# A change to a kernel

A Trainium2 kernel in raw Bass. Each change is traced through the code before it is run; then its result is given, and at the end why.

## The inputs

From the reference program:

~~~python
kernel_name = 'mk_seq_preln_d1_jaxref_r8_d7b363'
_drawn_inputs = setup_inputs
def setup_inputs(seed: int=0):
    np.random.seed(seed)
    _w = jnp.asarray
    def _L0_attn_setup():
        import jax, jax.numpy as jnp
        import numpy as np
        NUM_HEADS = 16
        DIM = 128
        key = jax.random.key(seed)
        kx, kwq, kbq, kwk, kbk = jax.random.split(key, 5)
        B, N, C = (2, 256, DIM)
        s = 1.0 / np.sqrt(C)
        return {'x': jax.random.normal(kx, (B, N, C), dtype=jnp.float32), 'Wq': jax.random.normal(kwq, (C, C), dtype=jnp.float32) * s, 'bq': jax.random.normal(kbq, (C,), dtype=jnp.float32) * 0.01, 'Wk': jax.random.normal(kwk, (C, C), dtype=jnp.float32) * s, 'bk': jax.random.normal(kbk, (C,), dtype=jnp.float32) * 0.01}
    _L0_attn_in = _L0_attn_setup()
    def _L0_ffn_setup():
        import jax, jax.numpy as jnp
        import numpy as np
        D_MODEL = 128
        N_EXPERTS = 8
        TOP_K = 2
        FFN_HIDDEN = 4 * D_MODEL
        key = jax.random.key(seed)
        ks = jax.random.split(key, 6)
        def xavier(k, shape):
            fan_in, fan_out = (shape[-2], shape[-1])
            lim = jnp.sqrt(6.0 / (fan_in + fan_out))
            return jax.random.uniform(k, shape, jnp.float32, -lim, lim)
        x = jax.random.normal(ks[0], (4, 256, D_MODEL), jnp.float32)
        w_gate = xavier(ks[1], (N_EXPERTS, D_MODEL))
        W1 = xavier(ks[2], (N_EXPERTS, D_MODEL, FFN_HIDDEN))
        b1 = jnp.zeros((N_EXPERTS, FFN_HIDDEN), jnp.float32)
        W2 = xavier(ks[3], (N_EXPERTS, FFN_HIDDEN, D_MODEL))
        b2 = jnp.zeros((N_EXPERTS, D_MODEL), jnp.float32)
        return {'x': x, 'w_gate': w_gate, 'W1': W1, 'b1': b1, 'W2': W2, 'b2': b2}
    _L0_ffn_in = _L0_ffn_setup()
    _d = {'L0_attn_x': _L0_attn_in['x'], 'L0_attn_Wq': _L0_attn_in['Wq'], 'L0_attn_bq': _L0_attn_in['bq'], 'L0_attn_Wk': _L0_attn_in['Wk'], 'L0_attn_bk': _L0_attn_in['bk'], 'L0_ffn_w_gate': _L0_ffn_in['w_gate'], 'L0_ffn_W1': _L0_ffn_in['W1'], 'L0_ffn_b1': _L0_ffn_in['b1'], 'L0_ffn_W2': _L0_ffn_in['W2'], 'L0_ffn_b2': _L0_ffn_in['b2']}
    _x0 = _d['L0_attn_x']
    _d['L0_attn_x'] = jax.random.normal(jax.random.fold_in(jax.random.key(seed), 1), (4, 512, 128), dtype=_x0.dtype)
    del _x0
    return _d
def setup_inputs(seed=0):
    import zlib
    import numpy as np
    out = dict(_drawn_inputs(seed))
    spreads = {'L0_ffn_b1': (0.0, 0.1), 'L0_ffn_b2': (0.0, 0.1)}
    factors = {'L0_attn_bq': 37.686, 'L0_attn_bk': 3.684}
    for name, (base, spread) in spreads.items():
        noise = np.random.default_rng([zlib.crc32(name.encode()), seed]).standard_normal(out[name].shape)
        drawn = base * np.exp(spread * noise) if base else spread * noise
        out[name] = jnp.asarray(drawn.astype(out[name].dtype))
    for name, factor in factors.items():
        out[name] = (out[name] * factor).astype(out[name].dtype)
    return out
~~~

## The kernel

This version passes the check below.

~~~python
from contextlib import ExitStack
import numpy as np
import concourse.bass as bass
from concourse import mybir
ALU = mybir.AluOpType
ACT = mybir.ActivationFunctionType
AX = mybir.AxisListType
F32 = mybir.dt.float32
F16 = mybir.dt.float16
U32 = mybir.dt.uint32
P = 128
WSCALE = 64.0
EPS = 1e-5
def preln_attention_moe(nc, x, wq, bq, wk, bk, w_gate, W1, b1, W2, b2, out):
    B, N, C = x.shape
    H, Dh = 16, C // 16
    E, _, F = W1.shape
    T = N // P
    G = H // 4
    HC = F // P
    RING = 8
    U = E * HC
    SCALE = float(C) ** -0.5
    assert C == P and Dh == 8 and N == 512
    with ExitStack() as ctx:
        def sb(name, shape, dt):
            return ctx.enter_context(nc.sbuf_tensor(name, shape, dt))
        def psum(name, shape, dt):
            return ctx.enter_context(nc.psum_tensor(name, shape, dt))
        def sem(name):
            return ctx.enter_context(nc.semaphore(name))
        ident = sb("ident", [P, P], F32)
        ident16 = sb("ident16", [P, P], F16)
        iota8 = sb("iota8", [P, E], F32)
        iota8i = sb("iota8i", [P, E], mybir.dt.int32)
        neg_half = sb("neg_half", [P, T], F32)
        pick = sb("pick", [2 * E, E, P], F16)
        wqk = sb("wqk", [P, 2 * C], F32)
        bqk = sb("bqk", [P, 2 * C], F32)
        rows = sb("rows", [P, P], F32)
        cols = sb("cols", [P, U + 2 * E], F32)
        b2s = sb("b2s", [P, E], F32)
        wf = sb("wf", [P, 2, U * P], F32)
        wh = sb("wh", [P, 2, U * P], F16)
        wl = sb("wl", [P, 2, U * P], F16)
        xt = sb("xt", [P, 2, T, C], F32)
        stats = sb("stats", [P, 2, T, 6], F32)
        mv = sb("mv", [P, 2, T, 2], F32)
        ve = sb("ve", [P, 2, T], F32)
        rstd = sb("rstd", [P, 2, T], F32)
        xn = sb("xn", [P, 2, T, C], F32)
        xT = sb("xT", [P, N], F32)
        qkf = sb("qkf", [P, T, 2 * C], F32)
        q_aug = sb("q_aug", [P, T, H, 32], F16)
        k_aug = sb("k_aug", [P, T, H, 32], F16)
        v_aug = sb("v_aug", [P, T, H, 32], F32)
        qT0 = sb("qT0", [P, G, N], F16)
        qT1 = sb("qT1", [P, 2, N], F16)
        kT = sb("kT", [P, G, N], F16)
        kTm = sb("kTm", [P, G, 4, N], F16)
        probs = sb("probs", [P, 4, 2, N], F32)
        avs = sb("avs", [P, 2, N], F32)
        rden = sb("rden", [P, 2, T, 4], F32)
        att = sb("att", [P, T, C], F32)
        x1 = sb("x1", [P, T, C], F32)
        x2f = sb("x2f", [P, N], F32)
        x2h = sb("x2h", [P, N], F16)
        x2l = sb("x2l", [P, N], F16)
        nl1 = sb("nl1", [P, T], F32)
        lsh = sb("lsh", [P, T, E], F32)
        gexp = sb("gexp", [P, T, E], F32)
        gsum = sb("gsum", [P, T], F32)
        grec = sb("grec", [P, T], F32)
        gate = sb("gate", [P, T, E], F32)
        top = sb("top", [P, T, 8], F32)
        topi = sb("topi", [P, T, 8], U32)
        topf = sb("topf", [P, T, 2], F32)
        pickd = sb("pickd", [P, 2, T, E], F32)
        cw = sb("cw", [P, T, E], F32)
        cwhl = sb("cwhl", [P, T, 2, E], F16)
        cwT = sb("cwT", [2 * E, N], F16)
        hf = sb("hf", [P, 4, N], F32)
        hh = sb("hh", [P, RING, N], F16)
        hl = sb("hl", [P, RING, N], F16)
        x1_prev = sb("x1_prev", [P, T, C], F32)
        ytmp = sb("ytmp", [P, 2, N], F32)
        accT = sb("accT", [P, N], F32)
        res = sb("res", [P, T, C], F32)
        cwb = wf[:, 0, :].rearrange("p (e n) -> p e n", e=E)
        SM = [psum(f"SM{i}", [P, N], F32) for i in range(2)]
        ST = psum("ST", [P, 2, 2, N], F32)
        AV = psum("AV", [P, N], F32)
        MISC = psum("MISC", [P, N], F32)
        MISC16 = MISC[:, :].bitcast(F16)
        SM16 = [s[:, :].bitcast(F16) for s in SM]
        UP = [ST[:, 0, i, :] for i in range(2)]
        Y = [ST[:, 1, i, :] for i in range(2)]
        s_const = sem("s_const")
        s_w = sem("s_w")
        s_rows = sem("s_rows")
        s_wf = [sem("s_w1"), sem("s_w2")]
        s_rowsT = sem("s_rowsT")
        s_cols = sem("s_cols")
        s_b2s = sem("s_b2s")
        s_wfs = sem("s_wfs")
        s_wh = sem("s_wh")
        s_wl = sem("s_wl")
        x_in = sem("x_in")
        ln_ve = [sem("ln1_ve"), sem("ln2_ve")]
        ln_rstd = [sem("ln1_rstd"), sem("ln2_rstd")]
        ln_done = [sem("ln1_done"), sem("ln2_done")]
        xT_full = sem("xT_full")
        xT_done = sem("xT_done")
        qk_full = sem("qk_full")
        qk_done = sem("qk_done")
        aug_hi = sem("aug_hi")
        aug_lo = sem("aug_lo")
        s_aug0 = sem("s_aug0")
        s_kTm = sem("s_kTm")
        kT_full = sem("kT_full")
        kT_done = sem("kT_done")
        qT_full = sem("qT_full")
        qT_done = sem("qT_done")
        km_in = [sem("km01_in"), sem("km23_in")]
        sm_full = sem("sm_full")
        sm_max = sem("sm_max")
        qr_full = sem("qr_full")
        qr_done = sem("qr_done")
        st_full = sem("st_full")
        exp_done = sem("exp_done")
        av_step = sem("av_step")
        av_done = sem("av_done")
        ot_full = sem("ot_full")
        ot_used = sem("ot_used")
        x1_done = sem("x1_done")
        x2_full = sem("x2_full")
        x2_done = sem("x2_done")
        x2l_done = sem("x2l_done")
        lg_full = sem("lg_full")
        lg_shift = sem("lg_shift")
        gexp_done = sem("gexp_done")
        cw_done = sem("cw_done")
        cwT_full = sem("cwT_full")
        cwT_done = sem("cwT_done")
        cwb_full = sem("cwb_full")
        cwb_done = sem("cwb_done")
        up_full = sem("up_full")
        gelu_done = sem("gelu_done")
        hh_done = sem("hh_done")
        hl_done = sem("hl_done")
        down_done = sem("down_done")
        comb_done = sem("comb_done")
        acc_done = sem("acc_done")
        fT_full = sem("fT_full")
        res_done = sem("res_done")
        x1p_done = sem("x1p_done")
        out_dma = sem("out_dma")
        dve_chain = sem("dve_chain")
        pool_chain = sem("pool_chain")
        SLOTS = 4 * G + 2
        SM_N = 4 * H
        PAIRS = G * 4 * 2
        LAG_DN = 4
        DEFER = 2 * HC
        QR = [-1, 3, 7, 11]
        def lead(b):
            return 16 if b == 0 else 32
        def sm_of_slot(b, s):
            if b == 0:
                starts = [16, 21, 26, 32] + list(range(36, SM_N + 1, 4))
            else:
                starts = list(range(32, SM_N, 3)) + [SM_N]
            starts += [SM_N] * (SLOTS + 1)
            return list(range(starts[s], min(starts[s + 1], SM_N)))
        SM_FROM = 3
        def sm_of_unit(u):
            starts = [0]
            while len(starts) <= U:
                u_ = len(starts) - 1
                starts.append(min(starts[-1] + (0 if u_ < SM_FROM else 2 if u_ % 2 and 11 <= u_ < 25 else 1), 32))
            return list(range(starts[u], starts[u + 1])) if u < U else []
        def steps(b):
            return max(U, units_down(b) + LAG_DN)
        def units_down(b):
            return U if b == B - 1 else U - DEFER
        def ot_slot(g):
            return 4 * g + 6 if g < G - 1 else SLOTS - 1
        block = ctx.enter_context(nc.Block())
        @block.sync
        def _(sp):
            sp.dma_start(xt[:, 0, :, :], x[0].rearrange("(t p) c -> p t c", p=P)).then_inc(x_in, 16)
            sp.dma_start(wqk[:, 0:C], wq).then_inc(s_w, 16)
            sp.dma_start(wqk[:, C:2 * C], wk).then_inc(s_w, 16)
            sp.dma_start(bqk[:, 0:C], bq.partition_broadcast(P)).then_inc(s_w, 16)
            sp.dma_start(bqk[:, C:2 * C], bk.partition_broadcast(P)).then_inc(s_w, 16)
            sp.dma_start(wf[:, 0, :].rearrange("p (e h) -> p e h", e=E), W1.rearrange("e d h -> d e h")).then_inc(s_wf[0], 16)
            sp.dma_start(rows[0:U, :], b1.rearrange("e (c h) -> (e c) h", h=P)).then_inc(s_rows, 16)
            sp.dma_start(rows[U:U + E, :], w_gate).then_inc(s_rows, 16)
            sp.dma_start(rows[U + E:U + 2 * E, :], b2).then_inc(s_rows, 16)
            sp.dma_start(wf[:, 1, :].rearrange("p (e c d) -> p e c d", e=E, c=HC),
                         W2.rearrange("e (c p) d -> p e c d", p=P)).then_inc(s_wf[1], 16)
            for b in range(B):
                if b == 0:
                    sp.wait_ge(s_kTm, 1)
                for n in range(2):
                    sp.wait_ge(kT_done, 2 * b + n + 1)
                    gs = slice(2 * n, 2 * n + 2)
                    for j in range(4):
                        sp.dma_start(kTm[32 * j:32 * j + 32, gs, j, :], kT[32 * j:32 * j + 32, gs, :]).then_inc(km_in[n], 16)
                if b >= 2:
                    sp.wait_ge(res_done, b - 1)
                    sp.dma_start(out[b - 2].rearrange("(t p) c -> p t c", p=P), res[:, :, :]).then_inc(out_dma, 16)
                if b + 1 < B:
                    if b >= 1:
                        sp.wait_ge(x1_done, G * b)
                    sp.dma_start(xt[:, (b + 1) % 2, :, :], x[b + 1].rearrange("(t p) c -> p t c", p=P)).then_inc(x_in, 16)
            sp.wait_ge(res_done, B - 1)
            sp.dma_start(out[B - 2].rearrange("(t p) c -> p t c", p=P), res[:, :, :]).then_inc(out_dma, 16)
            sp.wait_ge(res_done, B)
            sp.dma_start(out[B - 1].rearrange("(t p) c -> p t c", p=P), res[:, :, :]).then_inc(out_dma, 16)
            sp.wait_ge(out_dma, 16 * B)
        @block.gpsimd
        def _(pool):
            chain = [0]
            def link(ins):
                chain[0] += 1
                ins.then_inc(pool_chain, 1)
                pool.wait_ge(pool_chain, chain[0])
            def inv_sqrt(b, ln):
                pool.wait_ge(ln_ve[ln], b + 1)
                pool.tensor_tensor(rstd[:, ln, :], ve[:, ln, :], neg_half[:, :], ALU.pow).then_inc(ln_rstd[ln], 1)
            link(pool.memset(ident[:, :], 0.0))
            pool.memset(neg_half[:, :], -0.5).then_inc(s_const, 1)
            pool.affine_select(out=ident[:, :], in_=ident[:, :], compare_op=ALU.not_equal, fill=1.0,
                               base=0, pattern=[[-1, P]], channel_multiplier=1).then_inc(s_const, 1)
            pool.wait_ge(s_const, 2)
            pool.tensor_copy(ident16[:, :], ident[:, :]).then_inc(s_const, 1)
            inv_sqrt(0, 0)
            pool.memset(kTm[:, :, :, :], 0.0).then_inc(s_kTm, 1)
            pool.iota(iota8i[:, :], pattern=[[1, E]], base=0, channel_multiplier=0).then_inc(s_const, 1)
            link(pool.memset(pick[:, :, :], 0.0))
            for half in range(2):
                link(pool.affine_select(out=pick[:, :, :], in_=pick[:, :, :], compare_op=ALU.not_equal, fill=1.0,
                                        base=-half * E, pattern=[[-1, E], [0, P]], channel_multiplier=1))
            for n in range(2):
                pool.wait_ge(s_wh, n + 1)
                pool.tensor_tensor(wl[:, n, :], wf[:, n, :], wh[:, n, :], ALU.subtract).then_inc(s_wl, 1)
            def add_expert(b, e):
                pool.wait_ge(comb_done, E * b + e + 1)
                if e >= 2:
                    pool.wait_ge(acc_done, (E - 1) * b + e - 1)
                pool.tensor_tensor(accT[:, :], accT[:, :], ytmp[:, e % 2, :], ALU.add).then_inc(acc_done, 1)
            for b in range(B):
                if b + 1 < B:
                    inv_sqrt(b + 1, 0)
                inv_sqrt(b, 1)
                if b >= 1:
                    add_expert(b - 1, E - 2)
                for u in range(U):
                    v = b * U + u
                    pool.wait_ge(gelu_done, v + 1)
                    pool.wait_ge(hh_done, v + 1)
                    if v >= RING:
                        pool.wait_ge(down_done, v - RING + 1)
                    pool.tensor_tensor(hl[:, u % RING, :], hf[:, u % 4, :], hh[:, u % RING, :],
                                       ALU.subtract).then_inc(hl_done, 1)
                    if b >= 1 and u == 1:
                        add_expert(b - 1, E - 1)
                    w = u - LAG_DN - 2
                    if w >= 0 and w % HC == HC - 1 and w >= HC:
                        add_expert(b, w // HC)
                for e in range((U - LAG_DN - 2) // HC, units_down(b) // HC):
                    add_expert(b, e)
                if b + 1 < B:
                    pool.wait_ge(x1_done, G * (b + 1))
                    pool.tensor_copy(x1_prev[:, :, :], x1[:, :, :]).then_inc(x1p_done, 1)
        @block.scalar
        def _(act):
            qv = qkf[:, :, 0:C].rearrange("p t (h d) -> p t h d", d=Dh)
            kv = qkf[:, :, C:2 * C].rearrange("p t (h d) -> p t h d", d=Dh)
            def hi_part(b, n):
                act.wait_ge(qk_done, 2 * (b + 1))
                if b == 0:
                    act.wait_ge(s_aug0, 3)
                dst, src = [(k_aug[:, :, :, 0:8], kv), (k_aug[:, :, :, 8:16], kv), (q_aug[:, :, :, 0:8], qv),
                            (q_aug[:, :, :, 16:24], qv), (v_aug[:, :, :, 0:8], kv)][n]
                act.activation(dst, src, ACT.Copy).then_inc(aug_hi, 1)
            def take_kT(b, n):
                act.wait_ge(kT_full, 2 * b + n + 1)
                act.activation(kT[:, 2 * n:2 * n + 2, :].rearrange("p g n -> p (g n)"), SM16[n],
                               ACT.Copy).then_inc(kT_done, 1)
            def take_qr(b, g):
                act.wait_ge(qr_full, G * b + g + 1)
                act.activation(qT1[:, g % 2, :], MISC16[:, 0:N], ACT.Copy).then_inc(qr_done, 1)
            for n in range(4):
                hi_part(0, n)
            for n in range(2):
                take_kT(0, n)
            hi_part(0, 4)
            for n in range(2):
                act.wait_ge(s_wf[n], 16)
                act.activation(wf[:, n, :], wf[:, n, :], ACT.Copy, scale=WSCALE).then_inc(s_wfs, 1)
                act.wait_ge(s_wfs, n + 1)
                act.activation(wh[:, n, :], wf[:, n, :], ACT.Copy).then_inc(s_wh, 1)
            act.wait_ge(s_rowsT, 1)
            act.activation(cols[:, :], MISC[:, 0:U + 2 * E], ACT.Copy).then_inc(s_cols, 1)
            take_qr(0, 0)
            for b in range(B):
                for s in range(SLOTS):
                    for pr in range(2):
                        if s < 4 * G:
                            n = PAIRS * b + 2 * s + pr
                            act.wait_ge(st_full, n + 1)
                            if n >= 4:
                                act.wait_ge(av_step, (n - 4) // 2 + 1)
                            act.activation(probs[:, n % 4, :, :], ST[:, n % 2, :, :], ACT.Exp, scale=SCALE).then_inc(exp_done, 1)
                        if pr == 0 and s % 4 == 3 and s // 4 + 1 < G:
                            take_qr(b, s // 4 + 1)
                    if s == 4 * G and b + 1 < B:
                        for n in range(2):
                            hi_part(b + 1, n)
                    if s % 4 == 0 and s >= 4:
                        g = s // 4 - 1
                        act.wait_ge(av_step, 4 * (G * b + g + 1))
                        act.activation(avs[:, g % 2, :], AV[:, :], ACT.Copy).then_inc(av_done, 1)
                nxt = b + 1 < B
                if nxt:
                    for n in range(2, 5):
                        hi_part(b + 1, n)
                    for n in range(2):
                        take_kT(b + 1, n)
                act.wait_ge(x2_full, b + 1)
                act.activation(x2h[:, :], MISC[:, :], ACT.Copy).then_inc(x2_done, 1)
                act.activation(x2f[:, :], MISC[:, :], ACT.Copy).then_inc(x2_done, 1)
                act.wait_ge(lg_shift, b + 1)
                act.activation(gexp[:, :, :], lsh[:, :, :], ACT.Exp).then_inc(gexp_done, 1)
                for u in range(U):
                    v = b * U + u
                    act.wait_ge(up_full, v + 1)
                    if v >= 4:
                        act.wait_ge(hl_done, v - 3)
                    act.activation(hf[:, u % 4, :], UP[u % 2], ACT.Gelu, bias=cols[:, u:u + 1],
                                   scale=1.0 / WSCALE).then_inc(gelu_done, 1)
                    e = u - 8
                    if 0 <= e < E:
                        act.wait_ge(cwb_full, E * b + e + 1)
                        if e == 0 and b >= 1:
                            act.wait_ge(comb_done, E * b)
                        act.activation(cwb[:, e, :], MISC[:, :], ACT.Copy, scale=1.0 / WSCALE).then_inc(cwb_done, 1)
                if nxt:
                    take_qr(b + 1, 0)
        @block.vector
        def _(dve):
            chain = [0]
            def link(ins):
                chain[0] += 1
                ins.then_inc(dve_chain, 1)
                dve.wait_ge(dve_chain, chain[0])
            def ln_moments(ln, src):
                for t in range(T):
                    last = dve.bn_stats(stats[:, ln, t, :], src[:, t, :])
                link(last)
                for t in range(T):
                    last = dve.bn_aggr(mv[:, ln, t, :], stats[:, ln, t, :])
                link(last)
                dve.tensor_scalar(ve[:, ln, :], mv[:, ln, :, 1], EPS, None, ALU.add).then_inc(ln_ve[ln], 1)
            def ln_apply(b, ln, src):
                dve.wait_ge(ln_rstd[ln], b + 1)
                for t in range(T):
                    dve.tensor_scalar(xn[:, ln, t, :], src[:, t, :], mv[:, ln, t, 0:1], rstd[:, ln, t:t + 1],
                                      ALU.subtract, ALU.mult).then_inc(ln_done[ln], 1)
            def add_bias(b, n):
                dve.wait_ge(qk_full, 2 * b + n + 1)
                dve.tensor_tensor(qkf[:, 2 * n:2 * n + 2, :], SM[n][:, :].rearrange("p (t c) -> p t c", t=2),
                                  bqk[:, :].unsqueeze(1).broadcast_to([P, 2, 2 * C]), ALU.add).then_inc(qk_done, 1)
            def lo_part(b, n):
                dve.wait_ge(aug_hi, 5 * b + 2 * n + 1)
                dst, hi, c0 = [(k_aug[:, :, :, 16:24], k_aug[:, :, :, 0:8], C),
                               (q_aug[:, :, :, 8:16], q_aug[:, :, :, 0:8], 0)][n]
                dve.tensor_tensor(dst, qkf[:, :, c0:c0 + C].rearrange("p t (h d) -> p t h d", d=Dh), hi,
                                  ALU.subtract).then_inc(aug_lo, 1)
            def take_qT(b, n):
                dve.wait_ge(qT_full, 2 * b + n + 1)
                dve.tensor_copy(qT0[:, 2 * n:2 * n + 2, :].rearrange("p g n -> p (g n)"), SM16[n]).then_inc(qT_done, 1)
            def row_max(b, m):
                dve.wait_ge(sm_full, SM_N * b + m + 1)
                dve.tensor_reduce(q_aug[:, m % 4, m // 4, 24:25], SM[m % 2][:, :], AX.X, ALU.max,
                                  negate=True).then_inc(sm_max, 1)
            def take_xT(b):
                dve.wait_ge(xT_full, b + 1)
                dve.tensor_copy(xT[:, :], SM[0][:, :]).then_inc(xT_done, 1)
            def combine(b, e):
                dve.wait_ge(down_done, b * U + HC * (e + 1))
                dve.wait_ge(cwb_done, E * b + e + 1)
                if b + e == 0:
                    dve.wait_ge(s_b2s, 2)
                if e == 0 and b >= 1:
                    dve.wait_ge(fT_full, b)
                if e >= 3:
                    dve.wait_ge(acc_done, (E - 1) * b + e - 2)
                dst = accT[:, :] if e == 0 else ytmp[:, e % 2, :]
                dve.scalar_tensor_tensor(out=dst, in0=Y[e % 2], scalar=b2s[:, e:e + 1],
                                         in1=cwb[:, e, :], op0=ALU.add, op1=ALU.mult).then_inc(comb_done, 1)
            def finish(b):
                dve.wait_ge(fT_full, b + 1)
                if b >= 1:
                    dve.wait_ge(out_dma, 16 * b)
                if b + 1 < B:
                    dve.wait_ge(x1p_done, b + 1)
                src = x1_prev if b + 1 < B else x1
                dve.tensor_tensor(res[:, :, :], src[:, :, :], MISC[:, :].rearrange("p (t c) -> p t c", t=T),
                                  ALU.add).then_inc(res_done, 1)
            link(dve.memset(q_aug[:, :, :, :].rearrange("p t h r -> p (t h r)").bitcast(U32), 0))
            dve.memset(k_aug[:, :, :, :].rearrange("p t h r -> p (t h r)").bitcast(U32), 0).then_inc(s_aug0, 1)
            dve.wait_ge(x_in, 16)
            ln_moments(0, xt[:, 0, :, :])
            dve.memset(k_aug[:, :, :, 24:25], 1.0).then_inc(s_aug0, 1)
            ln_apply(0, 0, xt[:, 0, :, :])
            take_xT(0)
            link(dve.memset(v_aug[:, :, :, :], 0.0))
            dve.memset(v_aug[:, :, :, 8:9], 1.0).then_inc(s_aug0, 1)
            dve.wait_ge(s_w, 64)
            for n in range(2):
                add_bias(0, n)
            for n in range(2):
                lo_part(0, n)
            for n in range(2):
                take_qT(0, n)
            for m in range(lead(0)):
                row_max(0, m)
            dve.wait_ge(s_const, 4)
            dve.tensor_copy(iota8[:, :], iota8i[:, :]).then_inc(s_b2s, 1)
            dve.wait_ge(s_cols, 1)
            dve.tensor_scalar(b2s[:, :], cols[:, U + E:U + 2 * E], WSCALE, None, ALU.mult).then_inc(s_b2s, 1)
            for b in range(B):
                nxt = b + 1 < B
                for s in range(SLOTS):
                    for m in sm_of_slot(b, s):
                        row_max(b, m)
                    if nxt and s == 11:
                        dve.wait_ge(x_in, 16 * (b + 2))
                        ln_moments(0, xt[:, (b + 1) % 2, :, :])
                    if nxt and s == 12:
                        ln_apply(b + 1, 0, xt[:, (b + 1) % 2, :, :])
                    if nxt and s == 13:
                        take_xT(b + 1)
                    if nxt and s in (15, 16):
                        add_bias(b + 1, s - 15)
                    if nxt and s == 16:
                        lo_part(b + 1, 0)
                    for g in range(G):
                        if s == ot_slot(g):
                            dve.wait_ge(ot_full, G * b + g + 1)
                            ot = MISC[:, :].rearrange("p (t j r) -> p t j r", t=T, r=32)
                            link(dve.reciprocal(rden[:, g % 2, :, :], ot[:, :, :, 8]))
                            cols_g = slice(32 * g, 32 * g + 32)
                            dve.tensor_tensor(att[:, :, cols_g].rearrange("p t (j d) -> p t j d", d=Dh),
                                              ot[:, :, :, 0:8],
                                              rden[:, g % 2, :, :].unsqueeze(3).broadcast_to([P, T, 4, Dh]),
                                              ALU.mult).then_inc(ot_used, 1)
                            dve.wait_ge(ot_used, G * b + g + 1)
                            if b >= 1 and g == 0:
                                dve.wait_ge(x1p_done, b)
                            dve.tensor_tensor(x1[:, :, cols_g], xt[:, b % 2, :, cols_g], att[:, :, cols_g],
                                              ALU.add).then_inc(x1_done, 1)
                dve.wait_ge(x1_done, G * (b + 1))
                ln_moments(1, x1)
                ln_apply(b, 1, x1)
                if nxt:
                    lo_part(b + 1, 1)
                if b >= 1:
                    combine(b - 1, E - 2)
                dve.wait_ge(x2_done, 2 * (b + 1))
                dve.tensor_tensor(x2l[:, :], x2f[:, :], x2h[:, :], ALU.subtract).then_inc(x2l_done, 1)
                dve.wait_ge(lg_full, b + 1)
                lg = MISC[:, 0:T * E].rearrange("p (t e) -> p t e", e=E)
                def per_tile(a):
                    return a.unsqueeze(2).broadcast_to([P, T, E])
                link(dve.tensor_reduce(nl1[:, :], lg, AX.X, ALU.max))
                dve.tensor_tensor(lsh[:, :, :], lg, per_tile(nl1[:, :]), ALU.subtract).then_inc(lg_shift, 1)
                if nxt:
                    for n in range(2):
                        take_qT(b + 1, n)
                for u in range(steps(b) + 1):
                    if u < U:
                        v = b * U + u
                        dve.wait_ge(gelu_done, v + 1)
                        if v >= RING:
                            dve.wait_ge(down_done, v - RING + 1)
                        dve.tensor_copy(hh[:, u % RING, :], hf[:, u % 4, :]).then_inc(hh_done, 1)
                    if u == 0:
                        dve.wait_ge(gexp_done, b + 1)
                        link(dve.tensor_reduce(gsum[:, :], gexp[:, :, :], AX.X, ALU.add))
                        link(dve.reciprocal(grec[:, :], gsum[:, :]))
                        link(dve.tensor_tensor(gate[:, :, :], gexp[:, :, :], per_tile(grec[:, :]), ALU.mult))
                    if u == 1:
                        for t in range(T):
                            last = dve.max(top[:, t, :], gate[:, t, :])
                        link(last)
                        for t in range(T):
                            last = dve.max_index(topi[:, t, :], top[:, t, :], gate[:, t, :])
                        link(last)
                    if u == 2:
                        link(dve.tensor_copy(topf[:, :, :], topi[:, :, 0:2]))
                        for r in range(2):
                            last = dve.tensor_tensor(pickd[:, r, :, :], iota8[:, :].unsqueeze(1).broadcast_to([P, T, E]),
                                                     per_tile(topf[:, :, r]), ALU.is_equal)
                        link(last)
                    if u == 3:
                        link(dve.tensor_tensor(pickd[:, 0, :, :], pickd[:, 0, :, :], pickd[:, 1, :, :], ALU.add))
                        link(dve.tensor_tensor(cw[:, :, :], gate[:, :, :], pickd[:, 0, :, :], ALU.mult))
                        link(dve.tensor_copy(cwhl[:, :, 0, :], cw[:, :, :]))
                        dve.tensor_tensor(cwhl[:, :, 1, :], cw[:, :, :], cwhl[:, :, 0, :], ALU.subtract).then_inc(cw_done, 1)
                    if u == 7:
                        dve.wait_ge(cwT_full, b + 1)
                        dve.tensor_copy(cwT[:, :], MISC16[0:2 * E, 0:N]).then_inc(cwT_done, 1)
                    if b >= 1 and u == 1:
                        combine(b - 1, E - 1)
                    if b >= 1 and u == 5:
                        finish(b - 1)
                    if nxt:
                        for m in sm_of_unit(u):
                            row_max(b + 1, m)
                    w = u - LAG_DN - 1
                    if 0 <= w < units_down(b) and w % HC == HC - 1:
                        combine(b, w // HC)
            finish(B - 1)
        @block.tensor
        def _(pe):
            def turn_x(b):
                for t in range(T):
                    pe.wait_ge(ln_done[0], T * b + t + 1)
                    last = pe.transpose(SM[0][:, P * t:P * t + P], xn[:, 0, t, :], ident[:, :])
                last.then_inc(xT_full, 1)
            def project(b, t):
                pe.wait_ge(xT_done, b + 1)
                mm = pe.matmul(SM[t // 2][:, 256 * (t % 2):256 * (t % 2) + 256], xT[:, P * t:P * t + P],
                               wqk[:, :], start=True, stop=True)
                if t % 2:
                    mm.then_inc(qk_full, 1)
            def turn_k(b, n):
                pe.wait_ge(aug_hi, 5 * b + 2)
                pe.wait_ge(aug_lo, 2 * b + 1)
                for g in (2 * n, 2 * n + 1):
                    for t in range(T):
                        last = pe.transpose(SM16[n][:, N * (g % 2) + P * t:N * (g % 2) + P * t + P],
                                            k_aug[:, t, 4 * g:4 * g + 4, :].rearrange("p h r -> p (h r)"), ident16[:, :])
                last.then_inc(kT_full, 1)
            def turn_q(b, n):
                pe.wait_ge(aug_hi, 5 * b + 4)
                pe.wait_ge(aug_lo, 2 * b + 2)
                pe.wait_ge(kT_done, 2 * b + n + 1)
                for g in (2 * n, 2 * n + 1):
                    for t in range(T):
                        last = pe.transpose(SM16[n][:, N * (g % 2) + P * t:N * (g % 2) + P * t + P],
                                            q_aug[:, t, 4 * g:4 * g + 4, :].rearrange("p h r -> p (h r)"), ident16[:, :])
                last.then_inc(qT_full, 1)
            def score_max(b, m):
                if m % 32 == 0:
                    pe.wait_ge(km_in[m // 32], 64 * (b + 1))
                if m < 2:
                    pe.wait_ge(qT_done, 2 * (b + 1))
                if m >= 2:
                    pe.wait_ge(sm_max, SM_N * b + m - 1)
                h = m // 4
                pe.matmul(SM[m % 2][:, :], qT0[:, h // 4, P * (m % 4):P * (m % 4) + P], kTm[:, h // 4, h % 4, :],
                          start=True, stop=True).then_inc(sm_full, 1)
            def turn_qr(b, g):
                pe.wait_ge(sm_max, SM_N * b + 16 * (g + 1))
                if g >= 2:
                    pe.wait_ge(ot_used, G * b + g - 1)
                if g == 0 and b >= 1:
                    pe.wait_ge(cwb_done, E * b)
                for t in range(T):
                    last = pe.transpose(MISC16[:, P * t:P * t + P],
                                        q_aug[:, t, 4 * g:4 * g + 4, :].rearrange("p h r -> p (h r)"), ident16[:, :])
                last.then_inc(qr_full, 1)
            def score_pair(b, s, pr):
                g, c = s // 4, s % 4
                n = PAIRS * b + 2 * s + pr
                if n >= 2:
                    pe.wait_ge(exp_done, n - 1)
                if s == 0 and b >= 1:
                    pe.wait_ge(comb_done, E * b - DEFER // HC)
                if c == 0:
                    pe.wait_ge(qr_done, G * b + g + 1)
                for k in (2 * pr, 2 * pr + 1):
                    mm = pe.matmul(ST[:, n % 2, k % 2, :], kTm[:, g, k, P * c:P * c + P], qT1[:, g % 2, :],
                                   start=True, stop=True)
                mm.then_inc(st_full, 1)
            def values(b, s):
                g, c = s // 4, s % 4
                if c == 0 and G * b + g >= 1:
                    pe.wait_ge(av_done, G * b + g)
                for j in range(4):
                    pe.wait_ge(exp_done, PAIRS * b + 2 * s + j // 2 + 1)
                    last = pe.matmul(AV[32 * j:32 * j + 32, :], v_aug[:, c, 4 * g + j, :],
                                     probs[:, (2 * s + j // 2) % 4, j % 2, :], start=(c == 0), stop=(c == T - 1))
                last.then_inc(av_step, 1)
            def turn_out(b, g):
                pe.wait_ge(av_done, G * b + g + 1)
                if g >= 1:
                    pe.wait_ge(ot_used, G * b + g)
                if g + 2 <= G:
                    pe.wait_ge(qr_done, G * b + g + 2)
                for t in range(T):
                    last = pe.transpose(MISC[:, P * t:P * t + P], avs[:, g % 2, P * t:P * t + P], ident[:, :])
                last.then_inc(ot_full, 1)
            def turn_sum(b):
                pe.wait_ge(acc_done, (E - 1) * (b + 1))
                if b + 1 < B:
                    pe.wait_ge(lg_shift, b + 2)
                for t in range(T):
                    last = pe.transpose(MISC[:, P * t:P * t + P], accT[:, P * t:P * t + P], ident[:, :])
                last.then_inc(fT_full, 1)
            pe.wait_ge(s_const, 3)
            turn_x(0)
            pe.wait_ge(s_w, 64)
            for t in range(T):
                project(0, t)
            for n in range(2):
                turn_k(0, n)
            for n in range(2):
                turn_q(0, n)
            pe.wait_ge(s_rows, 48)
            pe.transpose(MISC[:, 0:U + 2 * E], rows[0:U + 2 * E, :], ident[0:U + 2 * E, 0:U + 2 * E]).then_inc(s_rowsT, 1)
            for m in range(lead(0)):
                score_max(0, m)
            pe.wait_ge(s_cols, 1)
            turn_qr(0, 0)
            def down(b, w):
                e, c = w // HC, w % HC
                v = b * U + w
                pe.wait_ge(hh_done, v + 1)
                if c == 0 and e >= 2:
                    pe.wait_ge(comb_done, E * b + e - 1)
                ws = slice(P * w, P * w + P)
                pe.matmul(Y[e % 2], wh[:, 1, ws], hh[:, w % RING, :], start=(c == 0), stop=False)
                pe.matmul(Y[e % 2], wl[:, 1, ws], hh[:, w % RING, :], start=False, stop=False)
                pe.wait_ge(hl_done, v + 1)
                pe.matmul(Y[e % 2], wh[:, 1, ws], hl[:, w % RING, :], start=False, stop=(c == HC - 1)).then_inc(down_done, 1)
            for b in range(B):
                nxt = b + 1 < B
                for s in range(SLOTS):
                    sm = sm_of_slot(b, s)
                    for m in sm[0:1]:
                        score_max(b, m)
                    for g in range(G):
                        if s == ot_slot(g):
                            turn_out(b, g)
                    if s < 4 * G:
                        score_pair(b, s, 0)
                    for m in sm[1:2]:
                        score_max(b, m)
                    if s < 4 * G:
                        score_pair(b, s, 1)
                    for m in sm[2:3]:
                        score_max(b, m)
                    if s in QR:
                        turn_qr(b, QR.index(s))
                    if nxt and s == 15:
                        project(b + 1, 2)
                        project(b + 1, 3)
                    if 1 <= s <= 4 * G:
                        values(b, s - 1)
                    for m in sm[3:]:
                        score_max(b, m)
                    if nxt and s == 13:
                        turn_x(b + 1)
                    if nxt and s == 14:
                        project(b + 1, 0)
                        project(b + 1, 1)
                if b >= 1:
                    for w in range(U - DEFER, U - DEFER + 3):
                        down(b - 1, w)
                if nxt:
                    for n in range(2):
                        turn_k(b + 1, n)
                if b >= 1:
                    for w in range(U - DEFER + 3, U - 3):
                        down(b - 1, w)
                for t in range(T):
                    pe.wait_ge(ln_done[1], T * b + t + 1)
                    last = pe.transpose(MISC[:, P * t:P * t + P], xn[:, 1, t, :], ident[:, :])
                last.then_inc(x2_full, 1)
                if nxt:
                    for n in range(2):
                        turn_q(b + 1, n)
                pe.wait_ge(x2_done, 2 * (b + 1))
                for t in range(T):
                    last = pe.matmul(MISC[:, E * t:E * t + E], x2f[:, P * t:P * t + P], cols[:, U:U + E],
                                     start=True, stop=True)
                last.then_inc(lg_full, 1)
                if b == 0:
                    pe.wait_ge(s_wl, 2)
                for u in range(steps(b)):
                    if u < U:
                        v = b * U + u
                        if u >= 2:
                            pe.wait_ge(gelu_done, v - 1)
                        w = slice(P * u, P * u + P)
                        pe.matmul(UP[u % 2], wh[:, 0, w], x2h[:, :], start=True, stop=False)
                        pe.matmul(UP[u % 2], wl[:, 0, w], x2h[:, :], start=False, stop=False)
                        if u == 0:
                            pe.wait_ge(x2l_done, b + 1)
                        pe.matmul(UP[u % 2], wh[:, 0, w], x2l[:, :], start=False, stop=True).then_inc(up_full, 1)
                    if u == 7:
                        pe.wait_ge(cw_done, b + 1)
                        if b >= 1:
                            pe.wait_ge(res_done, b)
                        for t in range(T):
                            last = pe.transpose(MISC16[0:2 * E, P * t:P * t + P],
                                                cwhl[:, t, :, :].rearrange("p a e -> p (a e)"), ident16[:, :])
                        last.then_inc(cwT_full, 1)
                    e = u - 8
                    if 0 <= e < E:
                        if e == 0:
                            pe.wait_ge(cwT_done, b + 1)
                        else:
                            pe.wait_ge(cwb_done, E * b + e)
                        pe.matmul(MISC[:, :], pick[:, e, :], cwT[:, :], start=True, stop=True).then_inc(cwb_full, 1)
                    if b >= 1 and u == 1:
                        for w in range(U - 3, U):
                            down(b - 1, w)
                    if b >= 1 and u == 5:
                        turn_sum(b - 1)
                    sm = sm_of_unit(u) if nxt else []
                    for m in sm[0:1]:
                        score_max(b + 1, m)
                    if nxt and u == U - 1:
                        turn_qr(b + 1, 0)
                    if 0 <= u - LAG_DN < units_down(b):
                        down(b, u - LAG_DN)
                    for m in sm[1:]:
                        score_max(b + 1, m)
            turn_sum(B - 1)
_INS = ["L0_attn_x", "L0_attn_Wq", "L0_attn_bq", "L0_attn_Wk", "L0_attn_bk",
        "L0_ffn_w_gate", "L0_ffn_W1", "L0_ffn_b1", "L0_ffn_W2", "L0_ffn_b2"]
def kernel(**inputs):
    import concourse.bacc as bacc
    from concourse.bass_utils import run_bass_kernel_spmd
    nc = bacc.Bacc("TRN2", target_bir_lowering=False, num_devices=1)
    arrays, args = {}, []
    for name in _INS:
        a = np.ascontiguousarray(inputs[name])
        arrays[name] = a
        args.append(nc.dram_tensor(name, a.shape, mybir.dt.from_np(a.dtype), kind="ExternalInput").ap())
    args.append(nc.dram_tensor("out", inputs["L0_attn_x"].shape, F32, kind="ExternalOutput").ap())
    preln_attention_moe(nc, *args)
    r = run_bass_kernel_spmd(nc, [arrays], core_ids=[0])
    return r.results[0]["out"]
~~~

## The check

Each version is built for the chip and then run in the instruction-level simulator with its race detector on. The run must end, and the outputs must be finite and agree with the reference within bounds. A version can fail by a data race, a semaphore race, a deadlock, NaN or inf, wrong values, a read of memory that it has not written, or a refusal by the build. The simulator fills memory that was never written with NaN and refuses most reads of bytes that still belong to an earlier tile. The race detector takes semaphore waits and drains, with what follows from them, as order. Queue order serves between TensorE's matmuls and transposes, except in the row-tile case below; on another engine it does not order a compute instruction's write after an earlier compute instruction's read, whatever the distance. It also counts as data races, when nothing orders them, two engines on one PSUM bank and 32-partition quadrant, reads included; two matmuls from different row tiles of one tiling mode into one bank and quadrant; and two Pool instructions in which different Q7 cores both read or both write the same 16 partitions, the cores being counted from each operand's start partition. A wait on an engine's compute instruction covers its earlier compute instructions. Most reads of SBUF or PSUM bytes last written under another tensor's name are refused, padding included.

## Change 1, to the kernel above

~~~diff
--- before.py
+++ after.py
@@ -341,14 +341,14 @@
                         act.wait_ge(hl_done, v - 3)
                     act.activation(hf[:, u % 4, :], UP[u % 2], ACT.Gelu, bias=cols[:, u:u + 1],
                                    scale=1.0 / WSCALE).then_inc(gelu_done, 1)
+                    if nxt and u == U - 4:
+                        take_qr(b + 1, 0)
                     e = u - 8
                     if 0 <= e < E:
                         act.wait_ge(cwb_full, E * b + e + 1)
                         if e == 0 and b >= 1:
                             act.wait_ge(comb_done, E * b)
                         act.activation(cwb[:, e, :], MISC[:, :], ACT.Copy, scale=1.0 / WSCALE).then_inc(cwb_done, 1)
-                if nxt:
-                    take_qr(b + 1, 0)
         @block.vector
         def _(dve):
             chain = [0]
@@ -645,6 +645,8 @@
                     sm = sm_of_slot(b, s)
                     for m in sm[0:1]:
                         score_max(b, m)
+                    if nxt and s == SLOTS - 1:
+                        turn_k(b + 1, 0)
                     for g in range(G):
                         if s == ot_slot(g):
                             turn_out(b, g)
@@ -674,8 +676,7 @@
                     for w in range(U - DEFER, U - DEFER + 3):
                         down(b - 1, w)
                 if nxt:
-                    for n in range(2):
-                        turn_k(b + 1, n)
+                    turn_k(b + 1, 1)
                 if b >= 1:
                     for w in range(U - DEFER + 3, U - 3):
                         down(b - 1, w)
@@ -727,7 +728,7 @@
                     sm = sm_of_unit(u) if nxt else []
                     for m in sm[0:1]:
                         score_max(b + 1, m)
-                    if nxt and u == U - 1:
+                    if nxt and u == U - 4:
                         turn_qr(b + 1, 0)
                     if 0 <= u - LAG_DN < units_down(b):
                         down(b, u - LAG_DN)
~~~

### Trace

1. Hunks in order.
 - ACT: `take_qr(b + 1, 0)` moves from after the unit loop to after the GELU of `u == U - 4`. It touches MISC, `qT1[:, 0]`, `qr_full`, `qr_done`.
 - PE: `turn_k(b + 1, 0)` is added at `s == SLOTS - 1`, before `turn_out`. It touches bank SM[0], `k_aug`, `aug_hi`, `aug_lo`, `kT_full`.
 - PE: the later loop over both halves becomes `turn_k(b + 1, 1)` alone, on SM[1].
 - PE: `turn_qr(b + 1, 0)` moves from u=31 to u=28.

2. Constants: E=8, HC=4, U=32, G=4, SLOTS=18, SM_N=64, DEFER=8. With a next batch, `units_down` is 24 and `steps` is max(32, 28)=32. So u=28 exists, and the last slot is 17.

3. Are the row maxima ready for `turn_qr` at u=28? It waits `sm_max` for 64(b+1)+16. `sm_of_unit` gives m=0 at u=3, m=7 at u=10, m=8,9 at u=11, m=10 at u=12, m=11,12 at u=13, m=13 at u=14 and m=14,15 at u=15. By u=27 the count is 25+7=32, the cap. PE has therefore issued every needed `score_max`, and DVE takes m=15 in its own u=15, after `gelu_done` for that unit. ACT reaches that GELU long before its new wait. Group 0 reads heads 0..3, exactly m=0..15; later maxima write heads 4..7. The wait closes it.

4. Is MISC free at u=28? The last `cwb_full` matmul is e=7 at u=15; `pe.wait_ge(cwb_done, E * b)` inside `turn_qr`, called with b+1, demands 8(b+1), so ACT has read all eight. DVE's `cwT` read is covered by `cwT_done` at u=8, and `finish(b-1)` by `res_done` at u=7. No MISC writer stands in u=29..31. The next are `turn_qr(b+1,1)` at slot 3, after `score_pair` at slot 0 waited `qr_done` G(b+1)+1, and `turn_out(b+1,0)`, which waits G(b+1)+2. No conflict on the bank.

5. Does ACT's early wait form a cycle? ACT does GELU 28, then waits `qr_full` G(b+1)+1. PE issues up 28, then `turn_qr`; its two waits need DVE u=15 and ACT u=15. Nothing there needs GELU 29. DVE at u=28 wants `gelu_done`, already given. `down` at u=28 has 24 < 24 false, so none is pending. For b=0, GELU 28 waits `hl_done` 25, whose Pool subtraction needs `down_done` 17, issued by PE at u=20. No cycle.

6. Overwrite of `qT1[:, 0]`: its last readers are group 2 `score_pair` matmuls, slots 8..11. ACT waited `st_full` for those and for later pairs. That orders the write. `qr_done` keeps its numbering, since `take_qr(b,3)` ran at slot 11.

7. Is SM[0] free at slot 17? `sm_of_slot` ends at m=63 in slot 10 for b=0 and for b>=1. Then `turn_x` uses SM[0] at 13, `project` t=0,1 at 14 and t=2,3 into SM[1] at 15. DVE reads SM[0] in `add_bias(b+1,0)`. `turn_k` waits `aug_hi` 5(b+1)+2; those increments come from `hi_part`, which waits `qk_done` 2(b+2), so both bias adds have finished. The read of SM[0] is ordered before the transposes.

8. Are `k_aug` values present? hi parts 0 and 1 are covered by `aug_hi`, the low part by `aug_lo` 2(b+1)+1. Columns 24 and up hold the initial fills. Could this wait hang? ACT runs the two hi parts at slot 16 before its `av_step` wait; DVE does `add_bias` 1 and `lo_part` at slot 16, before its slot 17 wait on `ot_full`. PE issued both projections by slot 15 and `values(b,15)` at 16. Every producer lies ahead of `turn_out(b,3)`, so moving `turn_k` before it blocks nobody.

9. Does the earlier `kT_full` lose an order? `take_kT(b+1,0)` stays after the ACT slots. SP then refills `kTm` groups 0,1 after `kT_done`; their readers, slots 0..7 and earlier `score_max`, precede slot 17 on PE, and a wait covers earlier PE instructions. The old kT DMA was covered by the `km_in` waits on PE before slot 17. Half 1 follows the same chain with its own count: half 0 increments first, half 1 second.

10. Accumulator side effect: the Trainium skill's PSUM page says a 2-byte transpose clears the bits of its bank. SM[0] holds no open group then, while AV and Y are other banks. `turn_q(b+1,0)` still waits `kT_done` before reusing SM[0].

11. No fault was found. The riskiest new access is the slot 17 transpose into SM[0], closed by `pe.wait_ge(aug_hi, 5 * b + 2)` through `qk_done`. The arithmetic is unchanged, so the forecast is a pass.

Verdict before the run: it passes the check (chance of passing: 95 in 100).

### Result

The version failed with a data race.

~~~text
PsumBankConflict: PSUM bank conflict (core 0): PE WRITE(ST) and the earlier Activation READ(ST) both use PSUM bank 2, partitions 0-31, and nothing orders them: the earlier instruction is Activation instruction #102 and engine PE is only synchronized with Activation instructions through #101.
Prior Instruction I-1013 : ACT Activation wait:S[hl_done]>=27 out=[dt.float32@hf_set+1024:[[2048, 128], [1, 512]]] in=[dt.float32@ST_set:[[2048, 128], [1, 512]], dt.float32@cols_set+30:[[48, 128], [1, 1]], 0.015625, 0] func=ActivationFunctionType.Gelu  update:S[gelu_done]++1
Current Instruction I-4105 :  PE Matmult wait:S[qr_done]>=5 out=[dt.float32@ST_set:[[2048, 128], [1, 512]]] in=[dt.float16@qT1_set:[[1024, 128], [1, 512]], dt.float16@kTm_set:[[8192, 128], [1, 128]]] start_tensor_calc=True stop_tensor_calc=True tile_size=(128, 128) tile_position=(0, 0) 
~~~

## Trying a fix

The message names a PE write and an Activation read of `ST` in bank 2. The GELU at `cols_set+30` is unit 30 and reads `UP[0]`, which is `ST[:, 0, 0, :]`. The matmult waiting `qr_done` >= 5 is `score_pair(1, 0, 0)`, writing that plane. Before the change `take_qr(b + 1, 0)` followed all GELUs, so `qr_done` covered units 30 and 31. Moved to `u == U - 4`, it covers the units through 28 only. The wait `gelu_done` >= v-1 at unit 31 reaches unit 29; nothing covers 30 or 31. The moved `take_qr` set this off. The repair must order both GELUs before slot 0's first pair, which writes `UP[0]` and `UP[1]`. A `gelu_done` wait there keeps both moves; the second pair uses the `Y` planes, guarded by `comb_done`.

~~~diff
--- before.py
+++ after.py
@@ -582,4 +582,5 @@
                     pe.wait_ge(exp_done, n - 1)
                 if s == 0 and b >= 1:
+                    pe.wait_ge(gelu_done, U * b)
                     pe.wait_ge(comb_done, E * b - DEFER // HC)
                 if c == 0:
~~~

At slot 0 of each later batch, PE waits for all 32b GELUs, so units 30 and 31 are ordered before either plane is overwritten. Units 28 to 31 need earlier `up_full` counts and Pool subtractions up to unit 27, which need `down` only through unit 19; all are issued before the wait, so no cycle appears. The count cannot run ahead, because the next GELU needs a later matmul. A further race hidden by the first remains a small risk. Chance of passing: 94 in 100.

The patched version passed the check.

The pass confirms the missing `gelu_done` order and that the added wait does not deadlock; the patched version was not run on a chip. The patch cures the fault and keeps both moves, which no run tested alone. It orders slightly more than the fault needs: `U * b` also holds the `UP[0]` matmul for GELU 31, where `U * b - 1` would do, with `U * b` before the `UP[1]` matmul.

## Why change 1 failed

A semaphore wait on a compute instruction's increment orders that instruction, the compute instructions before it on its engine, and what that engine's earlier waits had ordered; it says nothing of what stands behind. `pe.wait_ge(qr_done, G * b + g + 1)` protected the last GELU reads merely because `take_qr` stood behind the unit loop.

A chip could be harmed: the Trainium skill's PSUM page has a TensorE write against a ScalarE read in one bank and quadrant raise `PSUM_COLLISION` with wrong read data, and scores could overwrite unread up-projections.

The trace in hindsight. Steps 4 and 6 hold for MISC and `qT1`, but fell short by omission. Step 4 quoted the "`score_pair` at slot 0 waited `qr_done` G(b+1)+1" and used it only for MISC; step 6 used `qr_done` only for `qT1`. Neither asked what else PE had learned from that wait. Step 5 noted that "Nothing there needs GELU 29" as good news for deadlock, without asking who then waits for GELUs 30 and 31.

The alias `UP = [ST[:, 0, i, :] for i in range(2)]`, set beside the output `ST[:, n % 2, k % 2, :]`, should have prompted that question.

Step 11's pass therefore falls, and its choice of the slot 17 transpose as riskiest is wrong. The counts in steps 2, 3, 5 and 7 recount correctly, and the early `turn_k` also stands in the patched version, which passed.

To carry over. When an increment moves earlier on its engine's queue, list every wait on that semaphore and every instruction that the increment no longer follows. Then check that each access behind those waits that conflicts with one of these instructions, bank aliases such as `UP` and `ST` included, is still ordered after it in some other way.
